# Output-store ordering, input prefetch placement and PE waits in the pipelined attention and expert-FFN loop

A Trainium2 kernel in raw Bass, reviewed for correctness before it was run.

## The reference

~~~python
import numpy as np
import jax
import jax.numpy as jnp
def _softmax(x, axis=-1):
    return jax.nn.softmax(x, axis=axis)
def _gelu(x):
    return jax.nn.gelu(x, approximate=True)
def _silu(x):
    return jax.nn.silu(x)
def _sigmoid(x):
    return jax.nn.sigmoid(x)
def _layernorm(x, axis=-1, eps=1e-05):
    m = jnp.mean(x, axis=axis, keepdims=True)
    v = jnp.var(x, axis=axis, keepdims=True)
    return (x - m) / jnp.sqrt(v + eps)
def _scatter_add(tgt, idx, src, axis=0):
    return tgt.at[idx].add(src)
def _segment_sum(src, seg, n):
    return jax.ops.segment_sum(src, seg, n)
kernel_name = 'mk_flamingo_gated_d1_seqx_r8_118798'
def setup_inputs(seed: int=0):
    np.random.seed(seed)
    _w = jnp.asarray
    def _rec_inputs():
        import jax
        import jax.numpy as jnp
        _rk = jax.random.key(seed)
        x = -0.0002928 + 1 * jax.random.normal(jax.random.fold_in(_rk, 1), (16, 128, 256), jnp.float32)
        _lenS = 128 - jax.random.randint(jax.random.fold_in(_rk, 7), (16,), 0, max(1, 128 // 4) + 1, jnp.int32)
        _lenS2 = 128 - jax.random.randint(jax.random.fold_in(_rk, 8), (16,), 0, max(1, 128 // 4) + 1, jnp.int32)
        _ctx_2048P = jax.random.normal(jax.random.fold_in(_rk, 11), (16, 16, 256), jnp.float32)
        _ctx_2048c = jax.random.dirichlet(jax.random.fold_in(_rk, 511), 0.3 * jnp.ones((16,), jnp.float32), (16, 128))
        _ctx_2048t = jnp.einsum('bsk,bkd->bsd', _ctx_2048c, _ctx_2048P)
        _ctx_2048t = _ctx_2048t * jax.lax.rsqrt(jnp.mean(jnp.square(_ctx_2048t)) + 1e-12) * 0.953939
        ctx_2048 = -1.39393e-06 + 0.999914 * (_ctx_2048t + 0.3 * jax.random.normal(jax.random.fold_in(_rk, 611), (16, 128, 256), jnp.float32))
        _g = jax.random.normal(jax.random.fold_in(_rk, 9001), (2, 1), jnp.float32)
        _g = jnp.sign(_g) * jnp.maximum(jnp.abs(_g), 1.0) + (_g == 0) * 1.0
        g_xattn = _g[0]
        g_ffn = _g[1]
        return (x, ctx_2048, g_xattn, g_ffn)
    x, ctx_2048, g_xattn, g_ffn = _rec_inputs()
    def _L0_xattn_setup():
        import jax, jax.numpy as jnp
        import numpy as np
        HID = 256
        H = 32
        HK = 8
        G = H // HK
        D = HID // H
        T = 128
        W_ATT = 32
        W_SSM = 64
        def _heads(x, n):
            B, Tt, _ = x.shape
            return x.reshape(B, Tt, n, D).transpose(0, 2, 1, 3)
        def _attend(q, k, v):
            pos = jnp.arange(T)
            rel = pos[None, :] - pos[:, None]
            slopes = jnp.power(2.0, -8.0 * jnp.arange(H, dtype=jnp.float32) / H)
            alibi = slopes[:, None, None] * rel.astype(jnp.float32)
            bias = jnp.concatenate([alibi, alibi], axis=-1)
            delta = -rel
            ssm_mask = (delta >= 0) & (delta < W_SSM)
            att_mask = (delta >= 0) & (delta < W_ATT)
            mask = jnp.concatenate([ssm_mask, att_mask], axis=-1)
            scores = jnp.einsum('bhqd,bhkd->bhqk', q, k) / np.sqrt(D).astype(np.float32)
            scores = scores + bias[None]
            scores = jnp.where(mask[None, None], scores, -jnp.inf)
            wei = jax.nn.softmax(scores, axis=-1)
            return jnp.einsum('bhqk,bhkd->bhqd', wei, v)
        key = jax.random.key(seed)
        ks = jax.random.split(key, 8)
        s = lambda fan_in: 1.0 / np.sqrt(fan_in)
        return {'hidden_states': jax.random.normal(ks[0], (2, T, HID), jnp.float32), 'ssm_states': jax.random.normal(ks[1], (2, T, HID), jnp.float32), 'Wq': jax.random.normal(ks[2], (2 * HID, HID), jnp.float32) * s(2 * HID), 'Wk': jax.random.normal(ks[3], (HID, HK * D), jnp.float32) * s(HID), 'Wv': jax.random.normal(ks[4], (HID, HK * D), jnp.float32) * s(HID), 'Wsk': jax.random.normal(ks[5], (HID, HK * D), jnp.float32) * s(HID), 'Wsv': jax.random.normal(ks[6], (HID, HK * D), jnp.float32) * s(HID), 'Wo': jax.random.normal(ks[7], (HID, HID), jnp.float32) * s(HID)}
    _L0_xattn_all = _L0_xattn_setup()
    _L0_xattn_in = {k: v for k, v in _L0_xattn_all.items() if k in ('Wq', 'Wk', 'Wv', 'Wsk', 'Wsv', 'Wo')}
    del _L0_xattn_all
    def _L0_ffn_setup():
        import jax, jax.numpy as jnp
        import numpy as np
        B, T, D = (2, 128, 256)
        H, K, DK = (4, 8, 64)
        E = 2048
        NK = 128
        key = jax.random.key(seed)
        k1, k2, k3, k4, k5 = jax.random.split(key, 5)
        x = jax.random.normal(k1, (B, T, D), dtype=jnp.float32)
        Wq = jax.random.normal(k2, (D, 2 * H * DK), dtype=jnp.float32) * 0.02
        keys = jax.random.normal(k3, (H, NK, 2, DK), dtype=jnp.float32) * 0.02
        e_down = jax.random.normal(k4, (E, D), dtype=jnp.float32) * 0.01
        e_up = jax.random.normal(k5, (E, D), dtype=jnp.float32) * 0.01
        return {'x': x, 'Wq': Wq, 'keys': keys, 'e_down': e_down, 'e_up': e_up}
    _L0_ffn_all = _L0_ffn_setup()
    _L0_ffn_in = {k: v for k, v in _L0_ffn_all.items() if k in ('Wq', 'keys', 'e_down', 'e_up')}
    del _L0_ffn_all
    return {'x': x, 'ctx_2048': ctx_2048, 'g_xattn': g_xattn, 'g_ffn': g_ffn, 'L0_xattn_Wq': _L0_xattn_in['Wq'], 'L0_xattn_Wk': _L0_xattn_in['Wk'], 'L0_xattn_Wv': _L0_xattn_in['Wv'], 'L0_xattn_Wsk': _L0_xattn_in['Wsk'], 'L0_xattn_Wsv': _L0_xattn_in['Wsv'], 'L0_xattn_Wo': _L0_xattn_in['Wo'], 'L0_ffn_Wq': _L0_ffn_in['Wq'], 'L0_ffn_keys': _L0_ffn_in['keys'], 'L0_ffn_e_down': _L0_ffn_in['e_down'], 'L0_ffn_e_up': _L0_ffn_in['e_up']}
def reference(x, ctx_2048, g_xattn, g_ffn, L0_xattn_Wq, L0_xattn_Wk, L0_xattn_Wv, L0_xattn_Wsk, L0_xattn_Wsv, L0_xattn_Wo, L0_ffn_Wq, L0_ffn_keys, L0_ffn_e_down, L0_ffn_e_up):
    import jax
    import jax.numpy as jnp
    def _L0_xattn_ref(hidden_states, ssm_states, Wq, Wk, Wv, Wsk, Wsv, Wo):
        import jax, jax.numpy as jnp
        import numpy as np
        HID = 256
        H = 32
        HK = 8
        G = H // HK
        D = HID // H
        T = 128
        W_ATT = 32
        W_SSM = 64
        def _heads(x, n):
            B, Tt, _ = x.shape
            return x.reshape(B, Tt, n, D).transpose(0, 2, 1, 3)
        def _attend(q, k, v):
            pos = jnp.arange(T)
            rel = pos[None, :] - pos[:, None]
            slopes = jnp.power(2.0, -8.0 * jnp.arange(H, dtype=jnp.float32) / H)
            alibi = slopes[:, None, None] * rel.astype(jnp.float32)
            bias = jnp.concatenate([alibi, alibi], axis=-1)
            delta = -rel
            ssm_mask = (delta >= 0) & (delta < W_SSM)
            att_mask = (delta >= 0) & (delta < W_ATT)
            mask = jnp.concatenate([ssm_mask, att_mask], axis=-1)
            scores = jnp.einsum('bhqd,bhkd->bhqk', q, k) / np.sqrt(D).astype(np.float32)
            scores = scores + bias[None]
            scores = jnp.where(mask[None, None], scores, -jnp.inf)
            wei = jax.nn.softmax(scores, axis=-1)
            return jnp.einsum('bhqk,bhkd->bhqd', wei, v)
        B = hidden_states.shape[0]
        q = _heads(jnp.concatenate([ssm_states, hidden_states], axis=-1) @ Wq, H)
        k = _heads(hidden_states @ Wk, HK)
        v = _heads(hidden_states @ Wv, HK)
        ssm_k = _heads(ssm_states @ Wsk, HK)
        ssm_v = _heads(ssm_states @ Wsv, HK)
        rep = lambda x: jnp.repeat(x, G, axis=1)
        kcat = jnp.concatenate([rep(ssm_k), rep(k)], axis=2)
        vcat = jnp.concatenate([rep(ssm_v), rep(v)], axis=2)
        o = _attend(q, kcat, vcat)
        o = o.transpose(0, 2, 1, 3).reshape(B, T, HID)
        return o @ Wo
    def _L0_ffn_ref(x, Wq, keys, e_down, e_up):
        import jax, jax.numpy as jnp
        import numpy as np
        B, T, D = (2, 128, 256)
        H, K, DK = (4, 8, 64)
        E = 2048
        NK = 128
        b, t, d = x.shape
        q = (x @ Wq).reshape(b, t, H, 2, DK)
        q1, q2 = (q[..., 0, :], q[..., 1, :])
        sim1 = jnp.einsum('bthd,hkd->bthk', q1, keys[:, :, 0, :])
        sim2 = jnp.einsum('bthd,hkd->bthk', q2, keys[:, :, 1, :])
        s1, i1 = jax.lax.top_k(sim1, K)
        s2, i2 = jax.lax.top_k(sim2, K)
        all_scores = (s1[..., :, None] + s2[..., None, :]).reshape(b, t, H, K * K)
        all_indices = (i1[..., :, None] * NK + i2[..., None, :]).reshape(b, t, H, K * K)
        final_scores, pk_idx = jax.lax.top_k(all_scores, K)
        final_indices = jnp.take_along_axis(all_indices, pk_idx, axis=-1)
        w_down = e_down[final_indices]
        w_up = e_up[final_indices]
        hidden = jnp.einsum('btd,bthkd->bthk', x, w_down)
        hidden = jax.nn.silu(hidden)
        hidden = hidden * jax.nn.relu(final_scores)
        out = jnp.einsum('bthk,bthkd->btd', hidden, w_up)
        return out
    x = x + jnp.tanh(g_xattn[0]) * _L0_xattn_ref(_layernorm(x, axis=-1), ctx_2048, L0_xattn_Wq, L0_xattn_Wk, L0_xattn_Wv, L0_xattn_Wsk, L0_xattn_Wsv, L0_xattn_Wo)
    x = x + jnp.tanh(g_ffn[0]) * _L0_ffn_ref(_layernorm(x, axis=-1), L0_ffn_Wq, L0_ffn_keys, L0_ffn_e_down, L0_ffn_e_up)
    return x
_drawn_inputs = setup_inputs
def setup_inputs(seed=0):
    import zlib
    import numpy as np
    out = dict(_drawn_inputs(seed))
    spreads = {}
    factors = {'L0_ffn_Wq': 8.0, 'L0_ffn_keys': 8.0, 'L0_ffn_e_down': 8.0, 'L0_ffn_e_up': 8.0}
    for name, (base, spread) in spreads.items():
        noise = np.random.default_rng([zlib.crc32(name.encode()), seed]).standard_normal(out[name].shape)
        drawn = base * np.exp(spread * noise) if base else spread * noise
        out[name] = jnp.asarray(drawn.astype(out[name].dtype))
    for name, factor in factors.items():
        out[name] = (out[name] * factor).astype(out[name].dtype)
    return out
~~~

## The kernel before

This version passed the check below.

~~~python
from contextlib import ExitStack
import numpy as np
import concourse.bass as bass
from concourse import mybir
F32 = mybir.dt.float32
BF16 = mybir.dt.bfloat16
U32 = mybir.dt.uint32
ALU = mybir.AluOpType
ACT = mybir.ActivationFunctionType
AX_X = mybir.AxisListType.X
B, T, HID = 16, 128, 256
KC = HID // 128
NH, NKV, D = 32, 8, 8
NP = NH // 2
W_SSM, W_ATT = 64, 32
QB = 64
K1, K2, K3 = 128, 128, 96
KALL = K1 + K2 + K3
A3_LO = T - K3
Q_PART = [0, 0, 0, 1, 1, 2]
K_PART = [0, 1, 2, 0, 1, 0]
R_QK = len(Q_PART) * D
R_ALIBI, N_ALIBI = R_QK, 3
R_MASK = R_ALIBI + N_ALIBI
R_MAX, N_MAX = R_MASK + QB, 2
ROWS = R_MAX + N_MAX
MASKED = -1e30
FH, FK, DK, NK, E = 4, 8, 64, 128, 2048
NI1 = E // NK
NPICK = FH * FK
NG = T // 4
EPS = 1e-5
STORES = 5 * 16
QK_DMAS = len(Q_PART) * 2 * 16
M_DMAS = N_MAX * 16
NFILL = 12
def program(nc, x, ctx_t, g, wq, wk, wv, wsk, wsv, wo, fwq, keys_t, down_t, up,
            c_ident, c_krows, c_qrows, c_iota2, c_iota1, c_ranks, out):
    st = ExitStack()
    with st:
        def sb(name, shape, dt=F32):
            return st.enter_context(nc.sbuf_tensor(name, shape, dt))
        def ps(name):
            return st.enter_context(nc.psum_tensor(name, [128, 512], F32))
        def sem(name):
            return st.enter_context(nc.semaphore(name))
        wq_sb = sb("wq_sb", [128, 2 * KC, HID])
        wk_sb = sb("wk_sb", [128, 2, KC, NKV * D])
        wv_sb = sb("wv_sb", [128, 2, KC, NKV * D])
        wo_sb = sb("wo_sb", [128, 2, HID])
        fwq_sb = sb("fwq_sb", [128, KC, 2 * FH * DK])
        keys_sb = sb("keys_sb", [128, FH, NK])
        down_sb = sb("down_sb", [128, KC, E])
        up_sb = sb("up_sb", [128, NI1, HID])
        ident = sb("ident", [128, 128])
        iota2 = sb("iota2", [128, NK, NG], BF16)
        iota1 = sb("iota1", [128, 4, NI1, NG], BF16)
        ranks = sb("ranks", [128, FK])
        gates = sb("gates", [128, 2])
        half_neg = sb("half_neg", [128, 1])
        x_in = sb("x_in", [128, HID])
        x_res = sb("x_res", [128, HID])
        ctx_sb = sb("ctx_sb", [128, KC, T])
        stats = sb("stats", [128, 6])
        mv = sb("mv", [128, 2])
        var_eps = sb("var_eps", [128, 1])
        rstd = sb("rstd", [128, 1])
        xn = sb("xn", [128, HID])
        xn_t = sb("xn_t", [128, KC, T])
        qk_parts = sb("qk_parts", [128, 3, 3 * T], BF16)
        qk_rest = sb("qk_rest", [128, 3 * T])
        q_op = sb("q_op", [ROWS, NP, 2, 2 * QB], BF16)
        k_op = sb("k_op", [ROWS, NKV, KALL], BF16)
        v_sb = sb("v_sb", [128, 3, NKV, D + 1])
        m_neg = sb("m_neg", [128, NP, 2])
        mt_parts = sb("mt_parts", [2 * NP, N_MAX, 128], BF16)
        probs = sb("probs", [128, 2, 3, 512])
        rden = sb("rden", [128, 2 * NP])
        o_norm = sb("o_norm", [128, 2 * NP, D])
        o_t = sb("o_t", [128, 2, T])
        x2 = sb("x2", [128, HID])
        stats2 = sb("stats2", [128, 6])
        mv2 = sb("mv2", [128, 2])
        var_eps2 = sb("var_eps2", [128, 1])
        rstd2 = sb("rstd2", [128, 1])
        xn2 = sb("xn2", [128, HID])
        xn2_t = sb("xn2_t", [128, KC, T])
        fq_t = sb("fq_t", [128, FH, T])
        sims = sb("sims", [128, 2, FH, NK])
        top_s = sb("top_s", [128, 2, FH, FK])
        top_i = sb("top_i", [128, 2, FH, FK], U32)
        top_if = sb("top_if", [128, 2 * FH, FK])
        pair_s = sb("pair_s", [128, FH, FK, FK])
        fin_s = sb("fin_s", [128, FH, FK])
        fin_i = sb("fin_i", [128, NPICK], U32)
        rank12 = sb("rank12", [128, 2, NPICK], U32)
        hot_r = sb("hot_r", [128, 2 * NPICK, FK])
        val_r = sb("val_r", [128, 2 * NPICK, FK])
        pick_i = sb("pick_i", [128, 2, NPICK])
        beyond = sb("beyond", [128, NPICK])
        picks = sb("picks", [128, 3, NPICK])
        picks_t = sb("picks_t", [128, 3, NG])
        ib = sb("ib", [128, 2, NG], BF16)
        w_parts = sb("w_parts", [128, 3, NG], BF16)
        w_rest = sb("w_rest", [128, NG])
        hot2 = sb("hot2", [128, NK, NG], BF16)
        hot1 = sb("hot1", [128, 4 * NI1, NG], BF16)
        w_hot1 = sb("w_hot1", [128, 3, 4 * NI1, NG], BF16)
        th = sb("th", [128, 2, 512])
        hs = sb("hs", [128, NI1, T])
        act_t = sb("act_t", [128, NI1, T])
        y = sb("y", [128, HID])
        q_scratch = nc.dram_tensor("q_scratch", (3, D, NP, 2 * T), BF16, kind="Internal").ap()
        k_scratch = nc.dram_tensor("k_scratch", (3, D, NKV, KALL), BF16, kind="Internal").ap()
        score_ps = [ps("score_ps0"), ps("score_ps1")]
        o_ps = ps("o_ps")
        att_ps = ps("att_ps")
        h_ps = [ps("h_ps0"), ps("h_ps1")]
        c_ps = ps("c_ps")
        ffn_ps = ps("ffn_ps")
        coef_ps = [c_ps, h_ps[0], h_ps[1], c_ps]
        att_w_loaded = sem("att_w_loaded")
        ffn_w_loaded = sem("ffn_w_loaded")
        up_loaded = sem("up_loaded")
        x_loaded = sem("x_loaded")
        ctx_loaded = sem("ctx_loaded")
        res_loaded = sem("res_loaded")
        parts_stored = sem("parts_stored")
        operands_loaded = sem("operands_loaded")
        max_loaded = sem("max_loaded")
        out_stored = sem("out_stored")
        setup_done = sem("setup_done")
        wq_scaled = sem("wq_scaled")
        gates_ready = sem("gates_ready")
        var_ready = sem("var_ready")
        rstd_ready = sem("rstd_ready")
        xn_ready = sem("xn_ready")
        xn_transposed = sem("xn_transposed")
        xn_t_ready = sem("xn_t_ready")
        qk_projected = sem("qk_projected")
        v_projected = sem("v_projected")
        v_ready = sem("v_ready")
        first_v_ready = sem("first_v_ready")
        hi_ready = sem("hi_ready")
        rest_ready = sem("rest_ready")
        mid_ready = sem("mid_ready")
        parts_ready = sem("parts_ready")
        max_filled = sem("max_filled")
        max_taken = sem("max_taken")
        max_transposed = sem("max_transposed")
        max_split = sem("max_split")
        scores_filled = sem("scores_filled")
        exp_done = sem("exp_done")
        pv_done = sem("pv_done")
        o_normed = sem("o_normed")
        o_transposed = sem("o_transposed")
        o_t_ready = sem("o_t_ready")
        wo_done = sem("wo_done")
        x2_ready = sem("x2_ready")
        var2_ready = sem("var2_ready")
        rstd2_ready = sem("rstd2_ready")
        xn2_ready = sem("xn2_ready")
        xn2_transposed = sem("xn2_transposed")
        xn2_t_ready = sem("xn2_t_ready")
        fq_projected = sem("fq_projected")
        fq_t_ready = sem("fq_t_ready")
        sims_filled = sem("sims_filled")
        sims_ready = sem("sims_ready")
        hot2_ready = sem("hot2_ready")
        hot1_ready = sem("hot1_ready")
        h_filled = sem("h_filled")
        tanh_done = sem("tanh_done")
        hs_ready = sem("hs_ready")
        coef_filled = sem("coef_filled")
        act_ready = sem("act_ready")
        up_done = sem("up_done")
        y_ready = sem("y_ready")
        dve_step = sem("dve_step")
        block = st.enter_context(nc.Block())
        @block.sync
        def _(sp):
            def load(dst, src, s):
                sp.dma_start(dst, src).then_inc(s, 16)
            load(x_in[:, :], x[0, :, :], x_loaded)
            load(ctx_sb[:, :, :], ctx_t[0, :, :, :], ctx_loaded)
            load(ident[:, :], c_ident[:, :], att_w_loaded)
            load(wq_sb[:, :, :], wq.rearrange("(k p) n -> p k n", p=128), att_w_loaded)
            for a, (kk, vv) in enumerate(((wsk, wsv), (wk, wv))):
                load(wk_sb[:, a], kk.rearrange("(k p) n -> p k n", p=128), att_w_loaded)
                load(wv_sb[:, a], vv.rearrange("(k p) n -> p k n", p=128), att_w_loaded)
            load(k_op[R_ALIBI:ROWS, :, :], c_krows[:, :, :], att_w_loaded)
            load(q_op[R_ALIBI:R_MAX, :, :, :], c_qrows[:, :, :, :], att_w_loaded)
            load(wo_sb[:, :, :], wo[:, :, :], att_w_loaded)
            load(gates[:, :], g[:, :], att_w_loaded)
            def operands(i):
                sp.wait_ge(parts_ready, i + 1)
                load(q_scratch.rearrange("a d n t -> (d n) a t"), qk_parts[:, :, 0:2 * T], parts_stored)
                for a, lo, n, at in ((0, 0, QB, 0), (1, 0, QB, QB), (0, 0, T, K1), (1, A3_LO, K3, K1 + K2)):
                    load(k_scratch[:, :, :, at:at + n].rearrange("a d n t -> (d n) a t"),
                         qk_parts[64 * a:64 * a + 64, :, 2 * T + lo:2 * T + lo + n], parts_stored)
                sp.wait_ge(parts_stored, STORES * (i + 1))
                for r, (pq, pk) in enumerate(zip(Q_PART, K_PART)):
                    rows = slice(D * r, D * r + D)
                    load(q_op[rows, :, :, :].rearrange("r p b t -> r (p b t)"), q_scratch[pq].rearrange("d n t -> d (n t)"), operands_loaded)
                    load(k_op[rows, :, :].rearrange("r n t -> r (n t)"), k_scratch[pk].rearrange("d n t -> d (n t)"), operands_loaded)
            def prefetch(i):
                sp.wait_ge(xn_ready, i)
                load(x_in[:, :], x[i, :, :], x_loaded)
                sp.wait_ge(v_projected, i)
                load(ctx_sb[:, :, :], ctx_t[i, :, :, :], ctx_loaded)
            def residual(i):
                sp.wait_ge(x2_ready, i)
                load(x_res[:, :], x[i, :, :], res_loaded)
            def maxima(i):
                sp.wait_ge(max_split, i + 1)
                for part in range(N_MAX):
                    row = R_MAX + part
                    load(q_op[row:row + 1, :, :, :].rearrange("r p b t -> r (p b) t"), mt_parts[:, part, :], max_loaded)
            def store(j):
                sp.wait_ge(y_ready, j + 1)
                sp.dma_start(out[j, :, :], y[:, :]).then_inc(out_stored, 16)
            operands(0)
            load(fwq_sb[:, :, :], fwq.rearrange("(k p) n -> p k n", p=128), ffn_w_loaded)
            load(keys_sb[:, :, :], keys_t[:, :, :], ffn_w_loaded)
            load(ranks[:, :], c_ranks[:, :], ffn_w_loaded)
            prefetch(1)
            load(x_res[:, :], x[0, :, :], res_loaded)
            load(down_sb[:, :, :], down_t.rearrange("(k p) n -> p k n", p=128), ffn_w_loaded)
            load(iota2[:, :, :], c_iota2[:, :, :], ffn_w_loaded)
            load(iota1[:, :, :, :], c_iota1[:, :, :, :], ffn_w_loaded)
            maxima(0)
            load(up_sb[:, :, :], up.rearrange("(a p) n -> p a n", p=128), up_loaded)
            with sp.Fori(1, B - 1) as i:
                operands(i)
                prefetch(i + 1)
                residual(i)
                maxima(i)
                store(i - 1)
            operands(B - 1)
            residual(B - 1)
            maxima(B - 1)
            store(B - 2)
            store(B - 1)
            sp.wait_ge(out_stored, 16 * B)
        @block.gpsimd
        def _(pool):
            pool.memset(half_neg[:, :], -0.5).then_inc(setup_done, 1)
            pool.memset(v_sb[:, :, :, D:D + 1], 1.0).then_inc(setup_done, 1)
            pool.wait_ge(setup_done, 1)
            def norm1(i):
                pool.wait_ge(var_ready, i + 1)
                pool.tensor_tensor(rstd[:, :], var_eps[:, :], half_neg[:, :], ALU.pow).then_inc(rstd_ready, 1)
            def norm2(i):
                pool.wait_ge(var2_ready, i + 1)
                pool.tensor_tensor(rstd2[:, :], var_eps2[:, :], half_neg[:, :], ALU.pow).then_inc(rstd2_ready, 1)
            norm1(0)
            norm2(0)
            with pool.Fori(1, B) as i:
                norm1(i)
                norm2(i)
        @block.scalar
        def _(act):
            act.wait_ge(att_w_loaded, 10 * 16)
            nc.scalar.mul(wq_sb[:, :, :], wq_sb[:, :, :], float(D) ** -0.5).then_inc(wq_scaled, 1)
            nc.scalar.activation(gates[:, :], gates[:, :], ACT.Tanh).then_inc(gates_ready, 1)
            act.wait_ge(setup_done, 2)
            def att_head(i):
                act.wait_ge(xn_transposed, i + 1)
                nc.scalar.copy(xn_t[:, :, :], att_ps[:, 0:KC * T].rearrange("p (k t) -> p k t", t=T)).then_inc(xn_t_ready, 1)
            def att_parts(i):
                act.wait_ge(qk_projected, i + 1)
                act.wait_ge(parts_stored, STORES * i)
                blocks = "p (h b q) -> p b h q"
                nc.scalar.copy(qk_parts[:, 0, 0:2 * T].rearrange("p (b h q) -> p b h q", b=2, h=2),
                               score_ps[0][:, 0:2 * T].rearrange(blocks, h=2, b=2))
                nc.scalar.copy(qk_parts[:, 0, 2 * T:3 * T], score_ps[0][:, 2 * T:3 * T]).then_inc(hi_ready, 1)
                act.wait_ge(v_projected, i + 1)
                v = score_ps[1][:, 0:3 * NKV * D].rearrange("p (n h d) -> p n h d", n=3, d=D)
                nc.scalar.copy(v_sb[:, 1, :, 0:D], v[:, 1])
                nc.scalar.copy(v_sb[0:K3, 2, :, 0:D], v[0:K3, 2]).then_inc(v_ready, 1)
                act.wait_ge(rest_ready, i + 1)
                nc.scalar.copy(qk_parts[:, 1, :], qk_rest[:, :]).then_inc(mid_ready, 1)
            def ffn_head(j):
                act.wait_ge(xn2_transposed, j + 1)
                nc.scalar.copy(xn2_t[:, :, :], ffn_ps[:, 0:KC * T].rearrange("p (k t) -> p k t", t=T)).then_inc(xn2_t_ready, 1)
            def ffn_sims(j):
                act.wait_ge(fq_projected, j + 1)
                nc.scalar.copy(fq_t[:, :, :], c_ps[:, :].rearrange("p (h t) -> p h t", t=T)).then_inc(fq_t_ready, 1)
                act.wait_ge(sims_filled, j + 1)
                for half in range(2):
                    nc.scalar.copy(sims[:, half], h_ps[half][:, :].rearrange("p (h n) -> p h n", n=NK)).then_inc(sims_ready, 1)
            def tanhs(j):
                for c in range(4):
                    act.wait_ge(h_filled, 4 * j + c + 1)
                    nc.scalar.activation(th[:, c % 2, :], h_ps[c % 2][:, :], ACT.Tanh, scale=0.5).then_inc(tanh_done, 1)
            def exps(i):
                for c in range(4):
                    act.wait_ge(pv_done, 4 * i + c - 1 if c else 4 * i)
                    for s in range(3):
                        n = 3 * c + s
                        keys = K3 if s == 2 else 128
                        act.wait_ge(scores_filled, NFILL * i + n + 1)
                        nc.scalar.activation(probs[0:keys, c % 2, s, :], score_ps[n % 2][0:keys, :], ACT.Exp).then_inc(exp_done, 1)
            def att_tail(i):
                act.wait_ge(o_transposed, i + 1)
                src = att_ps[:, 0:2 * 128].rearrange("p (b h q) -> p h b q", b=2, h=2)
                nc.scalar.copy(o_t[:, :, :].rearrange("p h (b q) -> p h b q", b=2), src).then_inc(o_t_ready, 1)
            att_head(0)
            att_parts(0)
            exps(0)
            att_tail(0)
            with act.Fori(1, B) as i:
                att_head(i)
                ffn_head(i - 1)
                att_parts(i)
                ffn_sims(i - 1)
                tanhs(i - 1)
                exps(i)
                att_tail(i)
            ffn_head(B - 1)
            ffn_sims(B - 1)
            tanhs(B - 1)
        @block.vector
        def _(dve):
            v = nc.vector
            steps = {"n": 0}
            def link(ins):
                steps["n"] += 1
                ins.then_inc(dve_step, 1)
                dve.wait_ge(dve_step, steps["n"])
            def restart():
                dve.sem_clear(dve_step)
                steps["n"] = 0
            def norm(src, stats, mv, var_eps, rstd, xn, var_sem, rstd_sem, i):
                link(v.bn_stats(stats[:, :], src))
                link(v.bn_aggr(mv[:, :], stats[:, :]))
                v.tensor_scalar_add(var_eps[:, :], mv[:, 1:2], EPS).then_inc(var_sem, 1)
                dve.wait_ge(rstd_sem, i + 1)
                return v.tensor_scalar(xn[:, :], src, mv[:, 0:1], rstd[:, 0:1], ALU.subtract, ALU.mult)
            def att_head(i):
                dve.wait_ge(x_loaded, 16 * i + 16)
                dve.wait_ge(xn_transposed, i)
                norm(x_in[:, :], stats, mv, var_eps, rstd, xn, var_ready, rstd_ready, i).then_inc(xn_ready, 1)
            def att_parts(i):
                dve.wait_ge(hi_ready, i + 1)
                blocks, put = "p (h b q) -> p b h q", "p (b h q) -> p b h q"
                v.tensor_tensor(qk_rest[:, 0:2 * T].rearrange(put, b=2, h=2), score_ps[0][:, 0:2 * T].rearrange(blocks, h=2, b=2),
                                qk_parts[:, 0, 0:2 * T].rearrange(put, b=2, h=2), ALU.subtract)
                v.tensor_tensor(qk_rest[:, 2 * T:3 * T], score_ps[0][:, 2 * T:3 * T], qk_parts[:, 0, 2 * T:3 * T],
                                ALU.subtract).then_inc(rest_ready, 1)
                dve.wait_ge(mid_ready, i + 1)
                v.tensor_tensor(qk_parts[:, 2, :], qk_rest[:, :], qk_parts[:, 1, :], ALU.subtract).then_inc(parts_ready, 1)
            def first_v(upper):
                r = slice(64 * upper, 64 * upper + 64)
                src = score_ps[1][r, (1 - upper) * NKV * D:(2 - upper) * NKV * D]
                v.tensor_copy(v_sb[r, 0, :, 0:D], src.rearrange("p (h d) -> p h d", d=D)).then_inc(first_v_ready, 1)
            def top(j, att):
                for half in range(2):
                    dve.wait_ge(sims_ready, 2 * j + half + 1)
                    if att:
                        first_v(half)
                    for h in range(FH):
                        last = v.max(top_s[:, half, h], sims[:, half, h])
                link(last)
                for half in range(2):
                    for h in range(FH):
                        last = v.max_index(top_i[:, half, h], top_s[:, half, h], sims[:, half, h])
                link(v.tensor_tensor(pair_s[:, :, :, :], top_s[:, 0].unsqueeze(3).broadcast_to([128, FH, FK, FK]),
                                     top_s[:, 1].unsqueeze(2).broadcast_to([128, FH, FK, FK]), ALU.add))
                v.tensor_copy(top_if[:, :, :], top_i[:, :, :, :].rearrange("p a h k -> p (a h) k"))
                for h in range(FH):
                    last = v.max(fin_s[:, h], pair_s[:, h].rearrange("p a b -> p (a b)"))
                link(last)
                for h in range(FH):
                    last = v.max_index(fin_i[:, h * FK:(h + 1) * FK], fin_s[:, h], pair_s[:, h].rearrange("p a b -> p (a b)"))
                link(last)
                v.tensor_scalar(rank12[:, 0, :], fin_i[:, :], 3, None, ALU.logical_shift_right)
                link(v.tensor_scalar(rank12[:, 1, :], fin_i[:, :], FK - 1, None, ALU.bitwise_and))
                link(v.tensor_tensor(hot_r[:, :, :],
                                     rank12[:, :, :].rearrange("p a n -> p (a n)").unsqueeze(2).broadcast_to([128, 2 * NPICK, FK]),
                                     ranks[:, :].unsqueeze(1).broadcast_to([128, 2 * NPICK, FK]), ALU.is_equal))
                link(v.tensor_tensor(val_r[:, :, :].rearrange("p (a k) r -> p a k r", k=FK),
                                     hot_r[:, :, :].rearrange("p (a k) r -> p a k r", k=FK),
                                     top_if[:, :, :].unsqueeze(2).broadcast_to([128, 2 * FH, FK, FK]), ALU.mult))
                link(v.tensor_reduce(pick_i[:, :, :].rearrange("p a n -> p (a n)"), val_r[:, :, :], AX_X, ALU.add))
                v.tensor_scalar(beyond[:, :], pick_i[:, 0, :], float(NI1), float(NK - 1), ALU.is_ge, ALU.mult)
                v.tensor_scalar(picks[:, 0, :], pick_i[:, 0, :], float(NI1 - 1), None, ALU.min)
                link(v.tensor_scalar(picks[:, 2, :], fin_s[:, :, :].rearrange("p h k -> p (h k)"), 0.0, 0.5, ALU.max, ALU.mult))
                link(v.tensor_tensor(picks[:, 1, :], pick_i[:, 1, :], beyond[:, :], ALU.max))
                link(v.transpose(picks_t[:, :, :].rearrange("p a g -> p (a g)"), picks[:, :, :].rearrange("p a n -> p (a n)")))
                v.tensor_copy(ib[:, :, :], picks_t[:, 0:2, :])
                link(v.tensor_copy(w_parts[:, 0, :], picks_t[:, 2, :]))
                link(v.tensor_tensor(w_rest[:, :], picks_t[:, 2, :], w_parts[:, 0, :], ALU.subtract))
                v.tensor_tensor(hot2[:, :, :], iota2[:, :, :], ib[:, 1, :].unsqueeze(1).broadcast_to([128, NK, NG]),
                                ALU.is_equal).then_inc(hot2_ready, 1)
                link(v.tensor_copy(w_parts[:, 1, :], w_rest[:, :]))
                v.tensor_tensor(hot1[:, :, :], iota1[:, :, :, :].rearrange("p j a g -> p (j a) g"),
                                ib[:, 0, :].unsqueeze(1).broadcast_to([128, 4 * NI1, NG]), ALU.is_equal)
                link(v.tensor_tensor(w_parts[:, 2, :], w_rest[:, :], w_parts[:, 1, :], ALU.subtract))
                for part in range(3):
                    v.tensor_tensor(w_hot1[:, part], hot1[:, :, :],
                                    w_parts[:, part, :].unsqueeze(1).broadcast_to([128, 4 * NI1, NG]), ALU.mult).then_inc(hot1_ready, 1)
            def hidden(j, c):
                dve.wait_ge(tanh_done, 4 * j + c + 1)
                v.scalar_tensor_tensor(out=hs[:, 4 * c:4 * c + 4, :].rearrange("p a t -> p (a t)"), in0=th[:, c % 2, :],
                                       scalar=1.0, in1=h_ps[c % 2][:, :], op0=ALU.add, op1=ALU.mult).then_inc(hs_ready, 1)
            def maxima(i, n):
                dve.wait_ge(max_filled, NFILL * i + n + 1)
                bank = score_ps[n % 2]
                if n < 4:
                    dst, src = m_neg[:, 4 * n:4 * n + 4, 0], bank[:, :].rearrange("p (a k) -> p a k", k=K1)
                else:
                    m = n - 4
                    dst = m_neg[:, 2 * m:2 * m + 2, 1]
                    src = bank[:, 0:2 * (K2 + K3)].rearrange("p (a k) -> p a k", k=K2 + K3)
                v.tensor_reduce(dst, src, AX_X, ALU.max, negate=True).then_inc(max_taken, 1)
            def max_parts(i):
                dve.wait_ge(max_transposed, i + 1)
                dve.wait_ge(max_loaded, M_DMAS * i)
                mt = att_ps[0:2 * NP, 2 * T:3 * T]
                link(v.tensor_copy(mt_parts[:, 0, :], mt))
                v.tensor_tensor(mt_parts[:, 1, :], mt, mt_parts[:, 0, :], ALU.subtract).then_inc(max_split, 1)
            def activations(j):
                for c in range(4):
                    dve.wait_ge(coef_filled, 4 * j + c + 1)
                    if c == 0:
                        dve.wait_ge(hs_ready, 4 * j + 4)
                    gs = slice(c * 8, c * 8 + 8)
                    view = "p a (j g) -> p g j a"
                    v.tensor_tensor(act_t[:, :, :].rearrange(view, j=4)[:, gs],
                                    coef_ps[c][:, :].rearrange("p (g j a) -> p g j a", j=4, a=NI1),
                                    hs[:, :, :].rearrange(view, j=4)[:, gs], ALU.mult).then_inc(act_ready, 1)
            def ffn_tail(j):
                dve.wait_ge(up_done, j + 1)
                dve.wait_ge(out_stored, 16 * j)
                v.scalar_tensor_tensor(out=y[:, :], in0=ffn_ps[:, HID:2 * HID], scalar=gates[:, 1:2], in1=x2[:, :],
                                       op0=ALU.mult, op1=ALU.add).then_inc(y_ready, 1)
            def att_tail(i):
                dve.wait_ge(pv_done, 4 * i + 4)
                o = o_ps[:, 0:2 * NP * (D + 1)].rearrange("p (n d) -> p n d", d=D + 1)
                link(v.reciprocal(rden[:, :], o[:, :, D]))
                v.tensor_tensor(o_norm[:, :, :], o[:, :, 0:D], rden[:, :].unsqueeze(2).broadcast_to([128, 2 * NP, D]),
                                ALU.mult).then_inc(o_normed, 1)
                dve.wait_ge(wo_done, i + 1)
                dve.wait_ge(res_loaded, 16 * i + 16)
                v.scalar_tensor_tensor(out=x2[:, :], in0=att_ps[:, HID:2 * HID], scalar=gates[:, 0:1], in1=x_res[:, :],
                                       op0=ALU.mult, op1=ALU.add).then_inc(x2_ready, 1)
                dve.wait_ge(x2_ready, i + 1)
                dve.wait_ge(xn2_transposed, i)
                norm(x2[:, :], stats2, mv2, var_eps2, rstd2, xn2, var2_ready, rstd2_ready, i).then_inc(xn2_ready, 1)
            def batch(i, att, ffn):
                j = i - 1
                if att:
                    att_head(i)
                    att_parts(i)
                    dve.wait_ge(v_projected, i + 1)
                    if not ffn:
                        first_v(0)
                        first_v(1)
                if ffn:
                    top(j, att)
                for c in range(4):
                    if ffn:
                        hidden(j, c)
                    if att:
                        for n in range(3 * c, 3 * c + 3):
                            maxima(i, n)
                if att:
                    max_parts(i)
                if ffn:
                    activations(j)
                    ffn_tail(j)
                if att:
                    att_tail(i)
            dve.wait_ge(gates_ready, 1)
            batch(0, True, False)
            with dve.Fori(1, B) as i:
                restart()
                dve.wait_ge(ffn_w_loaded, 6 * 16)
                batch(i, True, True)
            restart()
            batch(B, False, True)
        @block.tensor
        def _(pe):
            mm = nc.tensor.matmul
            def att_head(i):
                pe.wait_ge(xn_ready, i + 1)
                pe.wait_ge(o_t_ready, i)
                for k in range(KC):
                    last = nc.tensor.transpose(att_ps[:, k * T:(k + 1) * T], xn[:, k * 128:(k + 1) * 128], ident[:, :])
                last.then_inc(xn_transposed, 1)
            def ffn_head(j):
                pe.wait_ge(xn2_ready, j + 1)
                for k in range(KC):
                    last = nc.tensor.transpose(ffn_ps[:, k * T:(k + 1) * T], xn2[:, k * 128:(k + 1) * 128], ident[:, :])
                last.then_inc(xn2_transposed, 1)
            def project(i):
                pe.wait_ge(ctx_loaded, 16 * i + 16)
                pe.wait_ge(xn_t_ready, i + 1)
                pe.wait_ge(exp_done, NFILL * i)
                src = [ctx_sb, xn_t]
                for c in range(2):
                    for k in range(2 * KC):
                        mm(score_ps[0][:, c * T:(c + 1) * T], wq_sb[:, k, c * 128:(c + 1) * 128],
                           src[k // KC][:, k % KC, :], start=(k == 0), stop=(k == 2 * KC - 1))
                for a in range(2):
                    for k in range(KC):
                        last = mm(score_ps[0][64 * a:64 * a + 64, 2 * T:3 * T], wk_sb[:, a, k, :], src[a][:, k, :],
                                  start=(k == 0), stop=(k == KC - 1))
                last.then_inc(qk_projected, 1)
                n = NKV * D
                for slot, a, rows, lo, m in ((0, 1, 64, 0, 64), (1, 0, 0, 0, T), (2, 1, 0, A3_LO, K3)):
                    for k in range(KC):
                        last = mm(score_ps[1][rows:rows + m, slot * n:(slot + 1) * n], src[a][:, k, lo:lo + m],
                                  wv_sb[:, a, k, :], start=(k == 0), stop=(k == KC - 1))
                last.then_inc(v_projected, 1)
            def sub_keys(j):
                pe.wait_ge(xn2_t_ready, j + 1)
                pe.wait_ge(act_ready, 4 * j)
                for h in range(FH):
                    for k in range(KC):
                        last = mm(c_ps[:, h * T:(h + 1) * T], fwq_sb[:, k, h * 128:(h + 1) * 128], xn2_t[:, k, :],
                                  start=(k == 0), stop=(k == KC - 1))
                last.then_inc(fq_projected, 1)
                pe.wait_ge(fq_t_ready, j + 1)
                for h in range(FH):
                    for half in range(2):
                        r = slice(64 * half, 64 * half + 64)
                        last = mm(h_ps[half][:, h * NK:(h + 1) * NK], fq_t[r, h, :], keys_sb[r, h, :], start=True, stop=True)
                last.then_inc(sims_filled, 1)
            def hidden(j, c):
                if c < 2:
                    pe.wait_ge(sims_ready, 2 * j + c + 1)
                else:
                    pe.wait_ge(hs_ready, 4 * j + c - 1)
                for a in range(4):
                    for k in range(KC):
                        at = (4 * c + a) * NK
                        last = mm(h_ps[c % 2][:, a * T:(a + 1) * T], down_sb[:, k, at:at + NK], xn2_t[:, k, :],
                                  start=(k == 0), stop=(k == KC - 1))
                last.then_inc(h_filled, 1)
            def max_scores(i, n):
                if n == 0:
                    pe.wait_ge(operands_loaded, QK_DMAS * (i + 1))
                    pe.wait_ge(rest_ready, i + 1)
                elif n == 1:
                    pe.wait_ge(v_ready, i + 1)
                    pe.wait_ge(first_v_ready, 2 * i + 2)
                else:
                    pe.wait_ge(max_taken, NFILL * i + n - 1)
                qb = 0 if n < 4 else 1
                pairs = range(4 * n, 4 * n + 4) if n < 4 else range(2 * (n - 4), 2 * (n - 4) + 2)
                lo, width = (0, K1) if qb == 0 else (K1, K2 + K3)
                for at, p in enumerate(pairs):
                    last = mm(score_ps[n % 2][:, at * width:(at + 1) * width],
                              q_op[0:R_MAX, p, qb, :],
                              k_op[0:R_MAX, p // 2, lo:lo + width], start=True, stop=True)
                last.then_inc(max_filled, 1)
            def transpose_max(i):
                pe.wait_ge(max_taken, NFILL * i + NFILL)
                pe.wait_ge(x2_ready, i)
                nc.tensor.transpose(att_ps[0:2 * NP, 2 * T:3 * T], m_neg[:, :, :].rearrange("p n b -> p (n b)"),
                                    ident[:, :]).then_inc(max_transposed, 1)
            def coefficients(j, c):
                if c == 0:
                    pe.wait_ge(hot2_ready, j + 1)
                    pe.wait_ge(hot1_ready, 3 * j + 3)
                elif c < 3:
                    pe.wait_ge(hs_ready, 4 * j + 2 + c)
                else:
                    pe.wait_ge(act_ready, 4 * j + 1)
                for gi in range(8):
                    gg = 8 * c + gi
                    for part in range(3):
                        last = mm(coef_ps[c][:, gi * 64:(gi + 1) * 64], hot2[:, :, gg], w_hot1[:, part, :, gg],
                                  start=(part == 0), stop=(part == 2))
                last.then_inc(coef_filled, 1)
            def scores(i, c, s):
                n = 3 * c + s
                if n == 0:
                    pe.wait_ge(max_loaded, M_DMAS * (i + 1))
                if n >= 2:
                    pe.wait_ge(exp_done, NFILL * i + n - 1)
                bank = score_ps[n % 2]
                for at in range(2):
                    kv = 2 * c + (at if s == 2 else s)
                    tile = 2 if s == 2 else at
                    qb = 0 if tile == 0 else 1
                    lo, keys = ((0, K1), (K1, K2), (K1 + K2, K3))[tile]
                    last = mm(bank[0:keys, at * 256:(at + 1) * 256], k_op[:, kv, lo:lo + keys],
                              q_op[:, 2 * kv:2 * kv + 2, qb, :], start=True, stop=True)
                last.then_inc(scores_filled, 1)
            def times_v(i, c):
                pe.wait_ge(exp_done, NFILL * i + 3 * c + 3)
                if c == 0:
                    pe.wait_ge(o_normed, i)
                for h in range(2):
                    kv = 2 * c + h
                    for pair in range(2):
                        p = 2 * kv + pair
                        cols = slice(pair * 128, pair * 128 + 128)
                        cols2 = slice(256 + pair * 128, 256 + pair * 128 + 128)
                        cols3 = slice(h * 256 + pair * 128, h * 256 + pair * 128 + 128)
                        w = D + 1
                        o0, o1 = o_ps[:, p * w:(p + 1) * w], o_ps[:, (NP + p) * w:(NP + p + 1) * w]
                        mm(o0, probs[:, c % 2, h, cols], v_sb[:, 0, kv, :], start=True, stop=True)
                        mm(o1, probs[:, c % 2, h, cols2], v_sb[:, 1, kv, :], start=True, stop=False)
                        last = mm(o1, probs[0:K3, c % 2, 2, cols3], v_sb[0:K3, 2, kv, :], start=False, stop=True)
                last.then_inc(pv_done, 1)
            def up_project(j, a):
                if a == 0:
                    pe.wait_ge(act_ready, 4 * j + 4)
                    pe.wait_ge(y_ready, j)
                last = mm(ffn_ps[:, HID:2 * HID], act_t[:, a, :], up_sb[:, a, :], start=(a == 0), stop=(a == NI1 - 1))
                if a == NI1 - 1:
                    last.then_inc(up_done, 1)
            def att_tail(i):
                pe.wait_ge(o_normed, i + 1)
                for qb in range(2):
                    last = nc.tensor.transpose(att_ps[:, qb * 128:(qb + 1) * 128],
                                               o_norm[:, qb * NP:(qb + 1) * NP, :].rearrange("p n d -> p (n d)"), ident[:, :])
                last.then_inc(o_transposed, 1)
                pe.wait_ge(o_t_ready, i + 1)
                for h in range(2):
                    last = mm(att_ps[:, HID:2 * HID], o_t[:, h, :], wo_sb[:, h, :], start=(h == 0), stop=(h == 1))
                last.then_inc(wo_done, 1)
            def batch(i, att, ffn):
                j = i - 1
                if att:
                    att_head(i)
                if ffn:
                    ffn_head(j)
                if att:
                    project(i)
                if ffn:
                    sub_keys(j)
                for c in range(4):
                    if ffn:
                        hidden(j, c)
                    if att:
                        for n in range(3 * c, 3 * c + 3):
                            max_scores(i, n)
                if att:
                    transpose_max(i)
                if ffn:
                    for c in range(4):
                        coefficients(j, c)
                for c in range(4):
                    if att:
                        for s in range(3):
                            scores(i, c, s)
                    if ffn:
                        for a in range(4 * c, 4 * c + 4):
                            up_project(j, a)
                    if att and c:
                        times_v(i, c - 1)
                if att:
                    times_v(i, 3)
                    att_tail(i)
            pe.wait_ge(att_w_loaded, 10 * 16)
            pe.wait_ge(wq_scaled, 1)
            pe.wait_ge(setup_done, 2)
            batch(0, True, False)
            pe.wait_ge(ffn_w_loaded, 6 * 16)
            pe.wait_ge(up_loaded, 16)
            with pe.Fori(1, B) as i:
                batch(i, True, True)
            batch(B, False, True)
def constants():
    import ml_dtypes
    bf = ml_dtypes.bfloat16
    keys = np.concatenate([np.arange(QB), np.arange(QB), np.arange(T), np.arange(A3_LO, T)])
    window = np.concatenate([np.full(QB, W_SSM), np.full(QB, W_ATT), np.full(K2, W_SSM), np.full(K3, W_ATT)])
    first = np.concatenate([np.zeros(K1), np.full(K2 + K3, QB)])
    delta = first[None, :] + np.arange(QB)[:, None] - keys[None, :]
    krows = np.concatenate([
        np.broadcast_to(keys, (N_ALIBI, KALL)),
        np.where((delta >= 0) & (delta < window[None, :]), 0.0, MASKED),
        np.ones((N_MAX, KALL)),
    ])
    krows = np.broadcast_to(krows[:, None, :], (ROWS - R_ALIBI, NKV, KALL)).astype(bf)
    slope = np.power(np.float32(2.0), (-8.0 * np.arange(NH, dtype=np.float32) / NH).astype(np.float32)).astype(np.float32)
    rest, parts = slope, []
    for _ in range(N_ALIBI):
        parts.append(rest.astype(bf))
        rest = rest - parts[-1].astype(np.float32)
    qrows = np.zeros((R_MAX - R_ALIBI, NP, 2, 2, QB), bf)
    qrows[:N_ALIBI] = np.stack(parts).reshape(N_ALIBI, NP, 1, 2, 1)
    qrows[N_ALIBI:] = np.eye(QB)[:, None, None, None, :]
    qrows = qrows.reshape(R_MAX - R_ALIBI, NP, 2, 2 * QB)
    iota2 = np.broadcast_to(np.arange(NK)[None, :, None], (128, NK, NG)).astype(bf)
    own = np.arange(128)[:, None] // 32 == np.arange(4)[None, :]
    iota1 = np.where(own[:, :, None], np.arange(NI1)[None, None, :], -1)
    iota1 = np.broadcast_to(iota1[..., None], (128, 4, NI1, NG)).astype(bf)
    return {
        "c_ident": np.eye(128, dtype=np.float32), "c_krows": krows, "c_qrows": qrows,
        "c_iota2": iota2, "c_iota1": iota1,
        "c_ranks": np.broadcast_to(np.arange(FK, dtype=np.float32), (128, FK)),
    }
def kernel(x, ctx_2048, g_xattn, g_ffn, L0_xattn_Wq, L0_xattn_Wk, L0_xattn_Wv, L0_xattn_Wsk, L0_xattn_Wsv,
           L0_xattn_Wo, L0_ffn_Wq, L0_ffn_keys, L0_ffn_e_down, L0_ffn_e_up):
    import concourse.bacc as bacc
    from concourse.bass_utils import run_bass_kernel_spmd
    a = np.asarray
    arrays = {
        "x": a(x),
        "ctx_t": a(ctx_2048).transpose(0, 2, 1).reshape(B, KC, 128, T).transpose(0, 2, 1, 3),
        "g": np.broadcast_to(np.concatenate([a(g_xattn), a(g_ffn)]), (128, 2)),
        "wq": a(L0_xattn_Wq).reshape(2 * HID, NP, 2, D).transpose(0, 2, 3, 1).reshape(2 * HID, HID),
        "wk": a(L0_xattn_Wk).reshape(HID, NKV, D).transpose(0, 2, 1).reshape(HID, NKV * D),
        "wv": a(L0_xattn_Wv),
        "wsk": a(L0_xattn_Wsk).reshape(HID, NKV, D).transpose(0, 2, 1).reshape(HID, NKV * D),
        "wsv": a(L0_xattn_Wsv),
        "wo": a(L0_xattn_Wo).reshape(NP, 2, D, HID).transpose(0, 2, 1, 3).reshape(128, 2, HID),
        "fwq": a(L0_ffn_Wq),
        "keys_t": a(L0_ffn_keys).transpose(2, 3, 0, 1).reshape(2 * DK, FH, NK),
        "down_t": a(L0_ffn_e_down).T, "up": a(L0_ffn_e_up),
        **constants(),
    }
    nc = bacc.Bacc("TRN2", target_bir_lowering=False, num_devices=1)
    aps = []
    for name, v in arrays.items():
        arrays[name] = v = np.ascontiguousarray(v)
        aps.append(nc.dram_tensor(name, v.shape, mybir.dt.from_np(v.dtype), kind="ExternalInput").ap())
    aps.append(nc.dram_tensor("out", (B, T, HID), F32, kind="ExternalOutput").ap())
    program(nc, *aps)
    r = run_bass_kernel_spmd(nc, [arrays], core_ids=[0])
    return r.results[0]["out"]
~~~

## The change

The change thins the synchronisation of the per-batch pipeline. The SP queue now waits for each output store to land and only then prefetches the next batch's `x` and context, so the arrival of `x` also tells VectorE that `y` is free. The per-trip `out_stored` wait leaves VectorE except in the drain batch, which loads no `x`. On TensorE, the `act_ready` wait in `sub_keys` and the `y_ready` wait in `up_project` are dropped because earlier waits in the same queue already cover them.

~~~diff
--- before.py
+++ after.py
@@ -218,8 +218,9 @@
                     load(q_op[row:row + 1, :, :, :].rearrange("r p b t -> r (p b) t"), mt_parts[:, part, :], max_loaded)
             def store(j):
                 sp.wait_ge(y_ready, j + 1)
                 sp.dma_start(out[j, :, :], y[:, :]).then_inc(out_stored, 16)
+                sp.wait_ge(out_stored, 16 * j + 16)
             operands(0)
             load(fwq_sb[:, :, :], fwq.rearrange("(k p) n -> p k n", p=128), ffn_w_loaded)
             load(keys_sb[:, :, :], keys_t[:, :, :], ffn_w_loaded)
             load(ranks[:, :], c_ranks[:, :], ffn_w_loaded)
@@ -231,18 +232,17 @@
             maxima(0)
             load(up_sb[:, :, :], up.rearrange("(a p) n -> p a n", p=128), up_loaded)
             with sp.Fori(1, B - 1) as i:
                 operands(i)
-                prefetch(i + 1)
                 residual(i)
                 maxima(i)
                 store(i - 1)
+                prefetch(i + 1)
             operands(B - 1)
             residual(B - 1)
             maxima(B - 1)
             store(B - 2)
             store(B - 1)
-            sp.wait_ge(out_stored, 16 * B)
         @block.gpsimd
         def _(pool):
             pool.memset(half_neg[:, :], -0.5).then_inc(setup_done, 1)
             pool.memset(v_sb[:, :, :, D:D + 1], 1.0).then_inc(setup_done, 1)
@@ -431,9 +431,8 @@
                                     coef_ps[c][:, :].rearrange("p (g j a) -> p g j a", j=4, a=NI1),
                                     hs[:, :, :].rearrange(view, j=4)[:, gs], ALU.mult).then_inc(act_ready, 1)
             def ffn_tail(j):
                 dve.wait_ge(up_done, j + 1)
-                dve.wait_ge(out_stored, 16 * j)
                 v.scalar_tensor_tensor(out=y[:, :], in0=ffn_ps[:, HID:2 * HID], scalar=gates[:, 1:2], in1=x2[:, :],
                                        op0=ALU.mult, op1=ALU.add).then_inc(y_ready, 1)
             def att_tail(i):
                 dve.wait_ge(pv_done, 4 * i + 4)
@@ -468,8 +467,10 @@
                 if att:
                     max_parts(i)
                 if ffn:
                     activations(j)
+                    if not att:
+                        dve.wait_ge(out_stored, 16 * j)
                     ffn_tail(j)
                 if att:
                     att_tail(i)
             dve.wait_ge(gates_ready, 1)
@@ -515,9 +516,8 @@
                                   wv_sb[:, a, k, :], start=(k == 0), stop=(k == KC - 1))
                 last.then_inc(v_projected, 1)
             def sub_keys(j):
                 pe.wait_ge(xn2_t_ready, j + 1)
-                pe.wait_ge(act_ready, 4 * j)
                 for h in range(FH):
                     for k in range(KC):
                         last = mm(c_ps[:, h * T:(h + 1) * T], fwq_sb[:, k, h * 128:(h + 1) * 128], xn2_t[:, k, :],
                                   start=(k == 0), stop=(k == KC - 1))
@@ -609,9 +609,8 @@
                 last.then_inc(pv_done, 1)
             def up_project(j, a):
                 if a == 0:
                     pe.wait_ge(act_ready, 4 * j + 4)
-                    pe.wait_ge(y_ready, j)
                 last = mm(ffn_ps[:, HID:2 * HID], act_t[:, a, :], up_sb[:, a, :], start=(a == 0), stop=(a == NI1 - 1))
                 if a == NI1 - 1:
                     last.then_inc(up_done, 1)
             def att_tail(i):
~~~

## The check

The check is the build for the chip, then a run in the instruction-level simulator with its race detector on. The run must end, and the outputs must be finite and agree with the reference within bounds. The ways it can end:

A. it passes
B. a data race: two accesses to the same memory (SBUF, PSUM or DRAM) that nothing orders, a PSUM bank conflict among them
C. a semaphore race: a wait that different increments can meet, or an increment or clear that is not ordered with a wait and can change what the wait sees
D. deadlock or hang: instructions wait on each other for ever, whether the build finds the cycle, the simulator stops, or the run times out
E. NaN or inf turns up in an output or on the way
F. wrong values: finite, but they differ from the reference by more than the check allows
G. a read of memory that was never written or still holds another tile's data, or an access out of bounds
H. the build refuses the kernel: no space, an operand or instruction that the hardware rules do not allow, or a check of the builder such as low-precision accumulation
I. the chip stops the program with an error

## The review, before the run

**`y`: VectorE writes it, the store DMA reads it.** This place deserves the least trust, because the direct wait is gone.
- `ffn_tail(j)` in batch i, with j = i-1, needs store j-1 finished, that is `out_stored` ≥ 16j.
- In trip i-1, SP runs `store(i-2)`, which now ends in `sp.wait_ge(out_stored, 16 * j + 16)` with j = i-2, so the value is 16(i-1).
- Only then does `prefetch(i)` issue the load of `x[i]`. VectorE opens batch i with `dve.wait_ge(x_loaded, 16 * i + 16)`, which only that load can satisfy. The chain gives exactly the removed bound.
- Batch 1 uses the `prefetch(1)` ahead of the loop and has no earlier store.
- Batch 15 uses `prefetch(15)` from trip 14, behind `store(13)`. Its `ffn_tail(14)` needs store 13, so it is covered.
- Batch 16 has no `att_head`. The explicit wait stays there, with 16·15 = 240, met by `store(14)`.

**`ffn_ps` upper half: PE writes, VectorE reads.**
- `up_project(j, 0)` must follow the read in `ffn_tail(j-1)`.
- PE has already passed `pe.wait_ge(xn2_ready, j + 1)` in `ffn_head(j)` of the same batch.
- That increment comes from `att_tail(j)` in VectorE batch j, which runs after `ffn_tail(j-1)`. VectorE is FIFO, and the passing kernel already lets a later increment cover an earlier instruction, as with `rest_ready` over two `tensor_tensor`s.
- The same wait keeps the transposes off the bank while VectorE reads it. ACT's read of the lower half is closed by `xn2_t_ready` in `sub_keys`.
- Batch 16 gets `xn2_ready` 16 from `att_tail(15)`, after `ffn_tail(14)`.

**`c_ps` and `h_ps`: PE overwrites, VectorE `activations(j-1)` reads.**
- The removed value was 4j. In the previous batch, PE passed `pe.wait_ge(act_ready, 4 * j + 4)` in `up_project(j-1, 0)`, which is the same 4j.
- It precedes `sub_keys(j)` in program order. For j = 0 the removed wait was trivial.
- The `act_t` guard itself remains.

**Moved prefetch.**
- `x_in` is still guarded by `xn_ready` i+1 and `ctx_sb` by `v_projected` i+1. One load per semaphore is in flight.
- The loop covers i = 1..14, so it loads 2..15, and the first two are loaded outside. Each of `x_loaded` and `ctx_loaded` reaches 256.
- `residual(i)` and `maxima(i)` run earlier on SP and keep their own waits (`x2_ready`, `max_split`). Nothing borrowed ordering from the prefetch.

**Deadlock.**
- `store(i-1)` needs `y_ready` i, from `ffn_tail(i-1)` in batch i. That needs `up_done`, then PE `up_project` interleaved with `scores(i, …)`, then `max_loaded` from `maxima(i)`.
- `maxima(i)` is issued before the store, as are `operands(i)` and `residual(i)`.
- The `x` and context of batch i came in trip i-1. Nothing in batch i waits for `prefetch(i+1)`, so there is no cycle. The prefetch is later, which costs time only.
- At the end, `store(14)` completes, releases VectorE's 240, `ffn_tail(15)` raises `y_ready` to 16, and `store(15)` follows.

**Semaphore counts.**
- `out_stored` has one store in flight, because SP waits after each. The last store waits for 256, replacing the removed final wait, so the program cannot end early.
- VectorE's 240 cannot be confused with the last store's increments. That store waits for `y_ready` 16, which VectorE raises after its own wait.
- `dve_step` clears are untouched.

**Other.**
- `q_scratch`, `q_op`, `k_op`, `qk_parts` and `mt_parts` keep their chains through `parts_ready`, `parts_stored`, `operands_loaded` and `max_loaded`.
- No shape, dtype, accumulation flag or arithmetic changes, so numerics, NaN and unwritten reads stay as in the passing version.
- The new loop wait is the same affine form as the others, so the build should accept it.

The remaining doubt is whether the race detector carries SP's wait through the issued load into `x_loaded`. A DMA cannot start before the SP instruction that issues it, so it should.

Chances: A 93, B 3, C 1, D 1, E 0, F 1, G 0, H 1, I 0.

Forecast: A

## The result

The version passed the check.

## An earlier try

An earlier version of this change failed with a data race:

~~~text
RaceCondition: Single-core race (core 0)
WRITE(y) without proper synchronization with prior op READ(y) that updates out_stored to 240, but this WRITE only waited on out_stored >= 224. The prior op is SDMA packets on HWDGE queue of SP (qSPDynamicHW) engines 0,1,2,3,4,5,6,7,8,9,10,11,12,13,14,15 (#383 on engine 0).
Prior Instruction I-183 :  SP DMACopy wait:S[y_ready]>=15 out=[dt.float32@out_set+458752:[[256, 128], [1, 256]]] in=[dt.float32@y_set:[[256, 128], [1, 256]]] queue=qSPDynamicHW mode=Copy oob_is_err=True cce_op=AluOpType.bypass single_packet=False ant_dge_precooked=True  update:S[out_stored]+=16
Current Instruction I-739 : DVE TensorScalarPtr wait:S[up_done]>=16 out=[dt.float32@y_set:[[256, 128], [1, 256]]] in=[dt.float32@ffn_ps_set+256:[[512, 128], [1, 256]], dt.float32@gates_set+1:[[2, 128], [1, 1]], dt.float32@x2_set:[[256, 128], [1, 256]]] op0=AluOpType.mult reverse0=False op1=AluOpType.add reverse1=False apply_transpose=False is_tensor_scalar_addr=False is_scalar_tensor_tensor=True is_tensor_tensor_scan=False negate_second_output=False  update:S[y_ready]++1
~~~

From that version to this one:

~~~diff
--- before.py
+++ after.py
@@ -233,10 +233,10 @@
             load(up_sb[:, :, :], up.rearrange("(a p) n -> p a n", p=128), up_loaded)
             with sp.Fori(1, B - 1) as i:
                 operands(i)
-                prefetch(i + 1)
                 residual(i)
                 maxima(i)
                 store(i - 1)
+                prefetch(i + 1)
             operands(B - 1)
             residual(B - 1)
             maxima(B - 1)
@@ -468,6 +468,8 @@
                     max_parts(i)
                 if ffn:
                     activations(j)
+                    if not att:
+                        dve.wait_ge(out_stored, 16 * j)
                     ffn_tail(j)
                 if att:
                     att_tail(i)
~~~

## Which parts matter

Each of these was run through the same check:

- the change without its part at lines 222 to 222 (from `operands(0)`) of the kernel before: failed with a semaphore race ("SemaphoreRace: The program ends on core 0 but no engine of the core is ordered after these semaphore increments. Wait for each on core 0 before the program ends (a plain Pool drain also waits for Pool's own DMAs): /   semaphore $109 out_stored: SP (I-180) (incremented it to 256)")
- the change without its part at lines 239 to 244 (from `operands(B - 1)`) of the kernel before: deadlocked ("DeadlockException: Deadlock detected! / simulate(): machine quiescent with 9 timeline(s) still parked — deadlock: /   core 0 I-106: parked on SemWait { wait: SyncWait { sync_type: semaphore, id: 125, ant_name: Some("parts_ready"), wait_mode: sem_ge_reg, wait_value: None, wait_reg: Some("SP_tmp_103") }, receive_overhead_ns: 0 }")
- the change without its part at lines 519 to 613 (from `pe.wait_ge(act_ready, 4 * j)`) of the kernel before: passed the check

## Why

**`y` in the drain batch.** This is the only place the earlier try was reported to break.
- The report's write waits for `up_done` ≥ 16, so it is `ffn_tail(15)`. The read waits for `y_ready` ≥ 15 and starts at `out` offset 458752 = 14·32768, so it is `store(14)`.
- VectorE held only 224, the completion of `store(13)`, and needed 240. Batch 16 loads no `x` and no operands, so no SP load issued after `store(14)` could inform it.
- The added `dve.wait_ge(out_stored, 16 * j)` under `if not att:` is 240 with j = 15. A value one store lower is the 224 that raced.

**`y` in the loop trips.** `ffn_tail(i-1)` needs `store(i-2)` finished.
- In trip i-1 SP waits `sp.wait_ge(out_stored, 16 * j + 16)` with j = i-2, then issues `prefetch(i)`. VectorE's `x_loaded` wait in batch i therefore covers that store.
- A second path gives the same bound. `operands(i)` also follows that wait, and VectorE meets it through `operands_loaded`, PE and `max_filled`, before `ffn_tail`.
- The earlier try had `prefetch(i + 1)` ahead of the store, and its report names only the drain write. There `x[15]` was issued ahead of `store(13)`, so `x_loaded` could not have carried 224. Other SP loads did, `residual(15)` among them. That fits the detector carrying SP's wait through a load, but does not prove it. The moved prefetch looks unnecessary for ordering; the drain wait with the old prefetch position was not run.

**The last store.** The final `sp.wait_ge(out_stored, 16 * B)` is gone. `store(15)` now waits for 256 itself. Without the wait in `store`, the run ended in a semaphore race over the increment to 256.

**The moved prefetch.** Without the part at lines 239 to 244, the old `prefetch(i + 1)` is deleted and the new one is not added; the final `sp.wait_ge(out_stored, 16 * B)` at line 244 stays.
- Two loads bring `x_loaded` to 32. VectorE's `att_head(2)` waits for 48.
- In code order `att_head(2)` stands before `att_parts(2)`, which raises `parts_ready`. SP's trip 2 opens with `sp.wait_ge(parts_ready, i + 1)`.
- VectorE waits for a load that no line issues, and SP waits for VectorE. The report shows SP parked on `parts_ready`; its value is in a register, so the trip comes from this count.

**`c_ps`, `h_ps` and `ffn_ps`.** PE has passed `pe.wait_ge(act_ready, 4 * j + 4)` in `up_project(j-1, 0)`, which is the removed 4j. `pe.wait_ge(xn2_ready, j + 1)` is met by an increment that follows `ffn_tail(j-1)` on VectorE, which implies the removed `y_ready` bound. The version passed without these two waits, and the run with both kept passed too, so the check does not depend on them.

**A slip that would hang (not run).** If `store(i - 1)` stood before `maxima(i)`, SP would wait for `y_ready`. VectorE's `ffn_tail` would wait for PE's `up_project`. PE stands earlier, at the `max_loaded` wait in `scores(i, 0, 0)`, which `maxima(i)` feeds.

**Not settled.** The run without the wait in `store` reported no race on `y` in the loop. The Trainium skill, "DMA: Bandwidth & Descriptors", says that within one queue of one engine a later descriptor's completion shows earlier ones have finished reading. That could explain the silence, because later loads use the same SP queue. So the runs do not show that the wait in `store` is what orders `y` in the loop.

## On a chip

No run on a chip is shown, so the pass says nothing of the time SP now spends blocked on each store. The `y` ordering rests on the Trainium skill's "DMA: Bandwidth & Descriptors", which says that only the full semaphore increment means all data has landed; the code waits for full multiples of 16.

## The review in hindsight

The forecast was right. The deciding step was tracing `y` separately through the loop and the drain: "Batch 16 has no `att_head`. The explicit wait stays there, with 16·15 = 240". That is the very write the earlier try got wrong. The line "The last store waits for 256, replacing the removed final wait" is confirmed by the run without the wait in `store`.

The earlier report fits the expectation that the detector carries SP's wait through an issued load, but does not prove it. VectorE was credited with 224, which it could have learned only through SP's loads.

One gap remains. The review rested the loop's ordering on `x_loaded` alone and did not see that `operands(i)` carries the same bound through `max_filled`. It therefore gave the prefetch move more weight than the evidence does. This did not affect the verdict.

## What to carry to other kernels

When a direct wait is replaced by a chain through another queue's loads, check the prologue and drain separately: a batch that has no such load does not learn of the latest store, as `ffn_tail(15)` did not in the earlier try. When a final completion wait is removed, find the line that still waits for the last increment; without one the program ended in a semaphore race. Before a wait is dropped, check whether a wait passed earlier in the same queue already implies its value, by equating the two numbers, as with 4j for `act_ready`, and that nothing clears the semaphore in between.
